# A change to a kernel

A Trainium2 kernel in raw Bass. Each change is traced through the code before it is run; then its result is given, and at the end why.

## The inputs

From the reference program:

~~~python
kernel_name = 'mk_sandwich_d1_jaxref_r4_190b6e'
_drawn_inputs = setup_inputs
def setup_inputs(seed: int=0):
    np.random.seed(seed)
    _w = jnp.asarray
    def _L0_attn_setup():
        import jax, jax.numpy as jnp
        import numpy as np
        H = 16
        def rotate_half(x):
            x1 = x[..., ::2]
            x2 = x[..., 1::2]
            return jnp.concatenate((-x2, x1), axis=-1)
        def rope_cache(n, hd):
            freqs = 10000.0 ** (-jnp.arange(0, hd, 2, dtype=jnp.float32) / hd)
            angles = jnp.arange(n, dtype=jnp.float32)[:, None] * freqs
            sin = jnp.sin(angles)
            cos = jnp.cos(angles)
            sin = jnp.stack([sin, sin], axis=-1).reshape(n, hd)
            cos = jnp.stack([cos, cos], axis=-1).reshape(n, hd)
            return (sin, cos)
        key = jax.random.key(seed)
        k1, k2, k3 = jax.random.split(key, 3)
        dim, inner = (256, 256)
        x = jax.random.normal(k1, (2, 512, dim), dtype=jnp.float32)
        w_qkv = jax.random.normal(k2, (dim, 3 * inner), dtype=jnp.float32) * dim ** (-0.5)
        w_out = jax.random.normal(k3, (inner, dim), dtype=jnp.float32) * inner ** (-0.5)
        b_out = jnp.zeros((dim,), dtype=jnp.float32)
        return {'x': x, 'w_qkv': w_qkv, 'w_out': w_out, 'b_out': b_out}
    _L0_attn_in = _L0_attn_setup()
    def _L0_ffn_setup():
        import jax, jax.numpy as jnp
        import numpy as np
        TOP_K = 2
        key = jax.random.key(seed)
        ks = jax.random.split(key, 7)
        B, L, D, H, E, S = (2, 512, 256, 128, 16, 512)
        s = lambda fan_in: (1.0 / np.sqrt(fan_in)).astype(np.float32)
        return {'x': jax.random.normal(ks[0], (B, L, D), jnp.float32), 'gate_w': jax.random.normal(ks[1], (E, D), jnp.float32) * s(D), 'w1': jax.random.normal(ks[2], (E, H, D), jnp.float32) * s(D), 'w2': jax.random.normal(ks[3], (E, D, H), jnp.float32) * s(H), 'sfc1': jax.random.normal(ks[4], (S, D), jnp.float32) * s(D), 'sfc2': jax.random.normal(ks[5], (S, D), jnp.float32) * s(D), 'sfc3': jax.random.normal(ks[6], (D, S), jnp.float32) * s(S)}
    _L0_ffn_in = _L0_ffn_setup()
    _d = {'L0_attn_x': _L0_attn_in['x'], 'L0_attn_w_qkv': _L0_attn_in['w_qkv'], 'L0_attn_w_out': _L0_attn_in['w_out'], 'L0_attn_b_out': _L0_attn_in['b_out'], 'L0_ffn_gate_w': _L0_ffn_in['gate_w'], 'L0_ffn_w1': _L0_ffn_in['w1'], 'L0_ffn_w2': _L0_ffn_in['w2'], 'L0_ffn_sfc1': _L0_ffn_in['sfc1'], 'L0_ffn_sfc2': _L0_ffn_in['sfc2'], 'L0_ffn_sfc3': _L0_ffn_in['sfc3']}
    _x0 = _d['L0_attn_x']
    _d['L0_attn_x'] = jax.random.normal(jax.random.fold_in(jax.random.key(seed), 1), (8, 512, 256), dtype=_x0.dtype)
    del _x0
    return _d
def setup_inputs(seed=0):
    import zlib
    import numpy as np
    out = dict(_drawn_inputs(seed))
    spreads = {'L0_attn_b_out': (0.0, 0.1)}
    factors = {}
    for name, (base, spread) in spreads.items():
        noise = np.random.default_rng([zlib.crc32(name.encode()), seed]).standard_normal(out[name].shape)
        drawn = base * np.exp(spread * noise) if base else spread * noise
        out[name] = jnp.asarray(drawn.astype(out[name].dtype))
    for name, factor in factors.items():
        out[name] = (out[name] * factor).astype(out[name].dtype)
    return out
~~~

## The kernel

This version passes the check below. Parts that the changes do not touch are left out, as marked.

~~~python
import concourse.bass as bass
from concourse import mybir
from contextlib import ExitStack
B, N, D, H, HD = 8, 512, 256, 16, 16
P = 128
QT = N // P
DC = D // P
GH = 4
NG = H // GH
EPS = 1e-5
F32 = mybir.dt.float32
F32R = mybir.dt.float32r
# ... lines 13 to 17 left out
def attention(nc, ctx, x_in, w_qkv, cos_in, sin_in, ident_in, rows_in, X, O, ident, ident_r):
    def sb(name, shape, dt=F32):
        return ctx.enter_context(nc.sbuf_tensor(name, shape, dt))
    def ps(name, shape):
        return ctx.enter_context(nc.psum_tensor(name, shape, F32))
    def sem(name):
        return ctx.enter_context(nc.semaphore(name))
# ... lines 25 to 42 left out
    qk = [sb(f"qk{i}", [P, QT, 2 * D]) for i in range(2)]
    v_aug = [sb(f"v_aug{i}", [P, QT, H, 2 * HD]) for i in range(2)]
    turned_hi = [sb(f"turned_hi{k}", [P, N], F32R) for k in "qk"]
    turned_lo = [sb(f"turned_lo{k}", [P, N], F32R) for k in "qk"]
# ... lines 47 to 51 left out
    turned = nc.dram_tensor("turned", (2, 2, 2, P, N), F32, kind="Internal").ap()
    negmax = [sb(f"negmax{i}", [P, QT, GH]) for i in range(2)]
    parts = sb("parts", [P, QT * GH, 2])
    part_r = sb("part_r", [P, QT * GH], F32R)
    max_rows = sb("max_rows", [2 * GH, N], F32R)
    o_t = sb("o_t", [P, N])
    rden = sb("rden", [P, QT * GH])
    score = ps("score", [P, 2, N])
    ring = [ps(f"ring{i}", [P, 2, N]) for i in range(2)]
# ... lines 61 to 68 stand in the diff
        sem(x) for x in "var_done rstd_done xn_done xt_ps xth_done xtl_done".split())
    qk_ps, qk_out, v_ps, v_done, rope_part, rope_part_v, rope_sum, qk_done = (
        sem(x) for x in "qk_ps qk_out v_ps v_done rope_part rope_part_v rope_sum qk_done".split())
    turn_ps, high_done, low_done, nat_ps, max_done, nm_hi, nm_done = (
        sem(x) for x in "turn_ps high_done low_done nat_ps max_done nm_hi nm_done".split())
    mt_ps, mt_done, sc_ps, exp_done, av_ps, ot_done, nt_ps, rden_done, on_done = (
        sem(x) for x in "mt_ps mt_done sc_ps exp_done av_ps ot_done nt_ps rden_done on_done".split())
    stored, placed = ([sem(f"{x}{k}") for k in "qk"] for x in ("stored", "placed"))
    max_placed = [sem(f"max_placed{i}") for i in range(2)]
    x_v = x_in.rearrange("b (t p) d -> p (b t) d", p=P)
    w_v = w_qkv.rearrange("(c p) n -> p c n", p=P)
    NGT = B * NG
    FILLS = 20
    LEAD = 14
    ROUNDS = [(G, r) for G in range(-5, NGT) for r in range(8)]
    TAIL = [(NGT, r) for r in range(4)]
    def natural_at(G, r):
        n = G * 8 + r + LEAD
        return (n // 8, n // 4 % 2, n % 4) if 0 <= n < NGT * 8 else None
    def av_at(G, r):
        if r % 2:
# ... lines 90 to 105 stand in the diff
        if (G, r) in FIRST:
            return FIRST[G, r]
        if r == 5:
# ... lines 109 to 120 stand in the diff
        return Gn * 8 + p * 4 + t
    def rope_products(engine, t, a, b, done):
        heads = lambda x: x.rearrange("p (h d) -> p h d", d=HD)
        src = heads(qk_raw[t % 2][:, :])
        c = cos[:, t, :].unsqueeze(1).broadcast_to([P, 2 * H, HD])
        engine.tensor_tensor(heads(a), src, c, ALU.mult).then_inc(done, 1)
        for half in range(2):
            cols = slice(8 * half, 8 * half + 8)
            engine.tensor_tensor(heads(b)[:, :, cols], src[:, :, 1 - half::2],
                                 sin[:, t, cols].unsqueeze(1).broadcast_to([P, 2 * H, 8]), ALU.mult).then_inc(done, 1)
    def wait_placed(engine, J, kind):
        engine.wait_ge(placed[kind], 16 * 6 * (J + 1))
    def operands(G, p):
# ... lines 134 to 148 stand in the diff
                sp.wait_ge(done, J * 2 + kind + 1)
                sp.dma_start(turned[J % 2, kind, part], src[kind][:, :].bitcast(F32)).then_inc(stored[kind], 16)
        def place(J, kind):
            sp.wait_ge(stored[kind], 32 * (J + 1))
            if J >= 3:
                sp.wait_ge(sc_ps, (J - 3) * 32 + 32)
            st = (q_st, k_st)[kind][J % 3]
            for off, part in ((0, 0), (16, 1 - kind), (32, kind)):
                heads = turned[J % 2, kind, part].rearrange("(h a d) n -> a d h n", a=2, d=HD)
                for a in range(2):
                    sp.dma_start(st[64 * a + off:64 * a + off + HD, :, :].bitcast(F32), heads[a]).then_inc(placed[kind], 16)
# ... lines 160 to 167 left out
        for i in range(3):
            for st, rows in ((q_st, zero_rows), (k_st, one_rows)):
                for a in range(2):
                    sp.dma_start(st[i][64 * a + 48:64 * a + 64, :, :].bitcast(F32),
                                 rows[:, :].unsqueeze(1).broadcast_to([HD, 4, N])).then_inc(rows_set, 16)
        sp.wait_ge(rows_set, 16 * 12)
# ... lines 174 to 203 stand in the diff
    def gpsimd_engine(pool):
        nc.gpsimd.memset(halves[:, :], -0.5)
        nc.gpsimd.memset(zero[:, :], 0.0).then_inc(zero_done, 1)
        nc.gpsimd.memset(zero_rows[:, :], 0.0)
        nc.gpsimd.memset(one_rows[:, :], 1.0).then_inc(consts, 1)
        for i in range(2):
            last = nc.gpsimd.memset(v_aug[i][:, :, :, :], 1.0)
        last.then_inc(ones_v, 1)
        pool.wait_ge(ones_v, 1)
        def row_scale(b):
            pool.wait_ge(var_done, b + 1)
# ... lines 215 to 221 stand in the diff
                pool.wait_ge(qk_done, n)
            if b > 1 and t == 0:
                pool.wait_ge(turn_ps, (b - 1) * QT)
# ... lines 225 to 230 stand in the diff
            maxima = negmax[Gn % 2][:, :, :].rearrange("p t i -> p (t i)")
            pool.wait_ge(max_done, Gn * 8 + 8)
            if Gn > 0:
                pool.wait_ge(mt_ps, Gn)
            nc.gpsimd.tensor_copy(part_r[:, :], maxima).then_inc(nm_hi, 1)
            pool.wait_ge(nm_hi, Gn + 1)
            nc.gpsimd.tensor_copy(parts[:, :, 0], part_r[:, :].bitcast(F32)).then_inc(nm_done, 1)
            nc.gpsimd.tensor_tensor(parts[:, :, 1], maxima, part_r[:, :].bitcast(F32), ALU.subtract).then_inc(nm_done, 1)
# ... lines 239 to 262 stand in the diff
                act.wait_ge(xt_ps, b * DC + n + 1)
                if b > 0 and n == 0:
                    act.wait_ge(v_ps, b * 2)
                nc.scalar.copy(xt_hi[:, n, :], bank[:, :]).then_inc(xth_done, 1)
            if what == "qk":
                act.wait_ge(qk_ps, b * QT + n + 1)
                if b * QT + n > 1:
                    act.wait_ge(qk_done, b * QT + n - 1)
                nc.scalar.copy(qk_raw[n % 2][:, :], bank[:, :]).then_inc(qk_out, 1)
            if what == "v":
                act.wait_ge(v_ps, b * 2 + n + 1)
                if b > 1 and n == 0:
# ... lines 275 to 286 stand in the diff
                    act.wait_ge(max_placed[(Gm - 1) % 2], 64 * ((Gm - 1) // 2 + 1))
                nc.scalar.copy(max_rows[:, :], misc[0:2 * GH, :]).then_inc(mt_done, 1)
            elif what != "n":
                a_job(Gm, what, p)
        def out_job(G):
            act.wait_ge(av_ps, G * QT + QT)
            if G > 0:
                act.wait_ge(nt_ps, G)
            nc.scalar.copy(o_t[:, :], av[:, :]).then_inc(ot_done, 1)
        act.wait_ge(tables, 48)
        nc.scalar.copy(ident_r[:, :], ident[:, :]).then_inc(w_hi_done, 1)
        act.wait_ge(w_loaded, 16)
# ... lines 299 to 305 stand in the diff
                before = G * QT + r // 2 - 1
                if before > 0:
                    act.wait_ge(av_ps, before)
                for a in range(2):
                    act.wait_ge(sc_ps, R * 2 + a + 1)
                    nc.scalar.activation(probs[r // 2 % 2][r % 2][:, a, :], score[:, a, :], ACT.Exp,
# ... lines 312 to 316 left out
        out_job(NGT - 1)
    def vector_engine(dve):
        def norm_stats(b, t):
            dve.sem_inc(held, 1)
            nc.vector.bn_stats(stats[:, t, :], X[:, b * QT + t, :]).then_inc(stats_done, 1)
# ... lines 322 to 328 left out
        def norm_apply(b, t):
            if t == 0:
                dve.wait_ge(rstd_done, b + 1)
                if b > 0:
                    dve.wait_ge(qk_done, b * QT)
                if b > 0:
                    dve.wait_ge(xt_ps, b * DC)
            nc.vector.tensor_scalar(xn[:, t, :], X[:, b * QT + t, :], meanvar[:, t, 0:1], rstd[:, t:t + 1],
                                    ALU.subtract, ALU.mult).then_inc(xn_done, 1)
        def xt_low(b, c, bank=misc):
# ... lines 339 to 347 stand in the diff
            if t == 0 and p == 0 and Gn > 1:
                dve.wait_ge(nm_done, (Gn - 1) * 2)
            nc.vector.tensor_reduce(negmax[Gn % 2][:, t, 2 * p:2 * p + 2], ring[t % 2][:, :, :], AX.X, ALU.max,
                                    negate=True).then_inc(max_done, 1)
        def normalise(Gn):
            b, g = Gn // NG, Gn % NG
            dve.wait_ge(nt_ps, Gn + 1)
            if Gn > 0:
                dve.wait_ge(on_done, Gn)
            view = misc[:, :].rearrange("p (t i) -> p t i", i=2 * HD)
            nc.vector.reciprocal(rden[:, :], view[:, :, HD]).then_inc(rden_done, 1)
            dve.wait_ge(rden_done, Gn + 1)
            nc.vector.tensor_tensor(
                O[:, b * QT:(b + 1) * QT, g * GH * HD:(g + 1) * GH * HD].rearrange("p t (i j) -> p t i j", i=GH),
                view[:, :, 0:HD].rearrange("p (t i) j -> p t i j", t=QT),
                rden[:, :].rearrange("p (t i) -> p t i", t=QT).unsqueeze(3).broadcast_to([P, QT, GH, HD]),
                ALU.mult).then_inc(on_done, 1)
        dve.wait_ge(x_first, 16)
        for t in range(QT):
            norm_stats(0, t)
        norm_aggregate(0)
        dve.wait_ge(w_hi_done, 2)
        nc.vector.tensor_tensor(w_lo[:, :, :], w_raw[:, :, :], w_hi[:, :, :].bitcast(F32),
                                ALU.subtract).then_inc(w_split, 1)
        for t in range(QT):
# ... lines 373 to 379 stand in the diff
        dve.wait_ge(tables, 48)
        for t in (1, 3):
            dve.wait_ge(qk_out, t + 1)
            pa, pb = (probs[1][0][:, i, :] for i in range(2))
            rope_products(nc.vector, t, pa, pb, rope_part_v)
            dve.wait_ge(rope_part_v, (t // 2 + 1) * 3)
            nc.vector.tensor_tensor(qk[0][:, t, :], pa, pb, ALU.add).then_inc(rope_sum, 1)
# ... lines 387 to 392 stand in the diff
                before = "n", NGT - 1, 0
            if before and before[0] == "xt":
# ... lines 395 to 412 stand in the diff
        def a_job(b, what, n, bank=misc):
            if what == "xt":
                if n == 0:
                    pe.wait_ge(xn_done, b * QT + QT)
                for t in range(QT):
                    last = nc.tensor.transpose(bank[:, t * P:(t + 1) * P], xn[:, t, n * P:(n + 1) * P], ident[:, :])
                last.then_inc(xt_ps, 1)
                return
            if what == "qk":
                if n == 0:
                    pe.wait_ge(xtl_done, b * DC + DC)
                tiles, cols, width = [n], slice(0, 2 * D), 2 * D
            else:
                tiles, cols, width = [2 * n, 2 * n + 1], slice(2 * D, 3 * D), D
            terms = [(k, t, c, x, w) for k, t in enumerate(tiles) for c in range(DC)
                     for x, w in ((xt_lo, w_hi), (xt_hi, w_lo), (xt_hi, w_hi))]
            for j, (k, t, c, x, w) in enumerate(terms):
                last = nc.tensor.matmul(bank[:, k * width:(k + 1) * width], x[:, c, t * P:(t + 1) * P], w[:, c, cols],
                                        start=j == 0, stop=j == len(terms) - 1, skip_group_check=True)
# ... lines 432 to 438 stand in the diff
                pe.wait_ge(low_done, Gm * 2 + n + 1)
            elif what == "m":
                pe.wait_ge(mt_done, Gm + 1)
            elif what == "n":
                pe.wait_ge(on_done, Gm + 1)
            elif what == "xt":
                pe.wait_ge(xtl_done, Gm * DC + n + 1)
            elif what == "qk":
# ... lines 447 to 462 stand in the diff
                    last = nc.tensor.transpose(misc[0:2 * GH, t * P:(t + 1) * P],
                                               parts[:, t * GH:t * GH + GH, :].rearrange("p i c -> p (i c)"), ident[:, :])
                last.then_inc(mt_ps, 1)
            elif what == "n":
                pe.wait_ge(ot_done, Gm + 1)
                for t in range(QT):
                    last = nc.tensor.transpose(misc[:, t * P:(t + 1) * P], o_t[:, t * P:(t + 1) * P], ident[:, :])
                last.then_inc(nt_ps, 1)
            else:
                a_job(Gm, what, p)
        def natural_scores(Gn, p, t):
            if t == 0:
                for kind in range(2):
                    wait_placed(pe, Gn // 2, kind)
# ... lines 477 to 479 left out
            half = ring[t % 2]
            for a in range(2):
                rows = slice(64 * a, 64 * a + 48)
                last = nc.tensor.matmul(half[:, a, :], q[rows, t * P:(t + 1) * P], k[rows, :],
# ... lines 484 to 491 left out
            q, k = operands(G, p)
            rows = slice(64 * a, 64 * a + 64)
            nc.tensor.matmul(score[:, a, :], k[rows, kt * P:(kt + 1) * P], q[rows, :], start=True, stop=True).then_inc(sc_ps, 1)
        def attend(G, kt):
            b, g = G // NG, G % NG
# ... lines 497 to 502 stand in the diff
                last = nc.tensor.matmul(av[32 * i:32 * i + 32, :], v_aug[b % 2][:, kt, g * GH + i, :],
                                        probs[kt % 2][i // 2][:, i % 2, :], start=kt == 0, stop=kt == QT - 1)
            last.then_inc(av_ps, 1)
        pe.wait_ge(w_hi_done, 2)
        pe.wait_ge(xn_done, QT)
        read_out = {"xt": xtl_done, "qk": qk_out, "v": v_done}
        for job, (what, n) in enumerate(A_JOBS):
            if job == DC:
                pe.wait_ge(w_split, 1)
                pe.wait_ge(xtl_done, DC)
            elif job > DC:
# ... lines 514 to 520 stand in the diff
            if natural_at(G, r):
                natural_scores(*natural_at(G, r))
            if 0 <= G < NGT:
                scores(G, r % 2, r // 2, 1)
            if av_at(G, r):
                attend(*av_at(G, r))
            if misc_at(G, r):
                misc_job(misc_at(G, r))
        attend(NGT - 1, QT - 1)
        misc_job(("n", NGT - 1, 0))
    return sync_engine, gpsimd_engine, scalar_engine, vector_engine, tensor_engine
NT = B * QT
E, HID = 16, 128
# ... lines 534 to 546 left out
def for_rows(engine, row):
    row(0)
    with engine.Fori(1, B) as b:
# ... lines 550 to 564 left out
def feed_forward(nc, ctx, w_out, b_out, gate_t, experts_t, iota_in, upper_in, steps_in, rows128_in, rows_in, rows_out, out, X, O, ident):
    def sb(name, shape, dt=F32):
        return ctx.enter_context(nc.sbuf_tensor(name, shape, dt))
    def sem(name):
        return ctx.enter_context(nc.semaphore(name))
# ... lines 570 to 573 left out
    CHUNK = ALL // B
# ... lines 575 to 601 left out
    def in_row(b):
        return not isinstance(b, int) or 0 <= b < B
    def row_steps(engine, step):
        for s in range(4):
            step(s)
        with engine.Fori(4, B - 1) as s:
            step(s)
        for s in range(B - 1, B + 3):
            step(s)
    with ExitStack() as sub:
        psem = lambda name: sub.enter_context(nc.semaphore("p_" + name))
        sbt = lambda name, shape, dt=F32: sub.enter_context(nc.sbuf_tensor("p_" + name, shape, dt))
        bank = lambda name, shape: sub.enter_context(nc.psum_tensor("p_" + name, shape, F32))
        small_in, small_hi, small_lo = (psem(x) for x in "small_in small_hi small_lo".split())
        raw_in, raw_hi, raw_lo = ([psem(f"{x}{h}") for h in range(2)] for x in ("raw_in", "raw_hi", "raw_lo"))
        flat_s, ta_s, ha_s, la_s, proj_s, bn1_s, ag1_s, var1_s, pow1_s, nmr1_s = (
            psem(x) for x in "flat ta ha la proj bn1 ag1 var1 pow1 nmr1".split())
        z_s, x1_s, bn2_s, ag2_s, var2_s, pow2_s, nmr2_s = (psem(x) for x in "z x1 bn2 ag2 var2 pow2 nmr2".split())
        x2_s, tc_s, keep_s, hc_s, lc_s, gate_s, lt_s, lg_s, chain_s, gap_s, ratio_s, route_s = (
            psem(x) for x in "x2 tc keep hc lc gate lt lg chain gap ratio route".split())
# ... lines 622 to 643 left out
        bank_a = [bank(f"a{c}", [P, N]) for c in range(DC)]
        bank_y = [bank(f"y{c}", [P, 2, D]) for c in range(2)]
        bank_c = [bank(f"c{c}", [P, N]) for c in range(DC)]
        bank_g = bank("g", [P, N])
        bank_l = bank("l", [P, QT, E])
# ... lines 649 to 687 left out
        def scalar(act):
            def split(s, h):
                act.wait_ge(raw_in[h], (s + 1) * 16)
                nc.scalar.copy(portion(s, h, 0), raw[h][:, :].rearrange("p (a r) -> p a r", r=P)).then_inc(raw_hi[h], 1)
            def copy_heads(b):
                if later(b):
                    act.wait_ge(ta_s, b * DC)
                nc.scalar.copy(heads[:, :, :], tiles_of(O, b)).then_inc(flat_s, 1)
            def step(s):
                if in_row(s):
                    for c in range(DC):
# ... lines 699 to 701 left out
                        nc.scalar.copy(ta_hi[:, c, :], bank_a[c][:, :]).then_inc(ha_s, 1)
                b = s - 2
                if in_row(b):
# ... lines 705 to 708 left out
                    for t in range(QT):
                        nc.scalar.activation(x2[:, t, :], one(X, b * QT + t), ACT.Identity,
                                             bias=nmr[1][:, t:t + 1], scale=rstd[1][:, t:t + 1]).then_inc(x2_s, 1)
                b = s - 3
                if in_row(b):
# ... lines 714 to 716 left out
                    nc.scalar.copy(lt[:, :], bank_g[0:E, :]).then_inc(lt_s, 1)
# ... lines 718 to 724 left out
                if in_row(b):
                    for c in range(DC):
# ... lines 727 to 729 left out
                        nc.scalar.copy(tc_hi[:, c, :], bank_c[c][:, :]).then_inc(hc_s, 1)
# ... lines 731 to 735 left out
                if in_row(s):
                    split(s, 0)
                    split(s, 1)
            act.wait_ge(small_in, 80)
            nc.scalar.copy(small_h[:, :], small_raw[:, :]).then_inc(small_hi, 1)
            copy_heads(0)
            row_steps(act, step)
        def vector(dve):
# ... lines 744 to 759 left out
            def step(s):
# ... lines 761 to 779 left out
                if in_row(b):
                    dve.wait_ge(z_s, b * QT + QT)
                    nc.vector.tensor_tensor(tiles_of(X, b), tiles_of(X, b), tiles_of(O, b), ALU.add).then_inc(x1_s, 1)
# ... lines 783 to 788 left out
                if in_row(b):
                    dve.wait_ge(x1_s, b + 1)
                    statistics(1, b, lambda t: one(X, b * QT + t), bn2_s, ag2_s, var2_s)
# ... lines 792 to 814 left out
        def tensor(pe):
            def transposes(banks, src, sem):
                for c in range(DC):
                    for t in range(QT):
                        last = nc.tensor.transpose(banks[c][:, t * P:(t + 1) * P], src[:, t, c * P:(c + 1) * P], ident[:, :])
                    last.then_inc(sem, 1)
# ... lines 821 to 825 left out
            def step(s):
# ... lines 827 to 832 left out
                if in_row(s - 3):
# ... lines 834 to 837 left out
                    for t in range(QT):
                        last = nc.tensor.transpose(bank_l[:, t, :], lt[:, t * P:(t + 1) * P], ident[0:E, 0:E])
                    last.then_inc(lg_s, 1)
                if in_row(s):
                    pe.wait_ge(la_s, s * DC + DC)
                    for k in range(2):
                        if later(s):
                            pe.wait_ge(z_s, s * QT - 2 + 2 * k)
                        for t in (2 * k, 2 * k + 1):
                            cols = slice(t * P, (t + 1) * P)
                            for bias_part in (small_l, small_h):
                                nc.tensor.matmul(bank_y[k][:, t % 2, :], first_row[:, :], bias_part[:, BIAS:BIAS + D],
                                                 start=t % 2 == 0 and bias_part is small_l, stop=False, skip_group_check=True)
# ... lines 851 to 866 left out
    HALF = B // 2
# ... lines 868 to 872 left out
    def shared_expert(stack, name, b0, moved_s, counted_s):
        (flat_s, tr_s, hi_s, lo_s, a_s, g_s, silu_s, h_s, hh_s, hl_s, y_s, out_s) = (
            stack.enter_context(nc.semaphore(f"{name}_{x}")) for x in "flat tr hi lo a g silu h hh hl y out".split())
# ... lines 876 to 882 left out
        class Steps:
            banks, out = bank_y, out_s
            def copy_row(act, r):
                if later(r):
                    act.wait_ge(tr_s, r * DC)
                nc.scalar.copy(flat[:, :, :], tiles_of(O, b0 + r)).then_inc(flat_s, 1)
            def high(act, r):
                for c in range(DC):
# ... lines 891 to 893 left out
                    nc.scalar.copy(t_hi[:, c, :], bank_t[c][:, :]).then_inc(hi_s, 1)
            def silus(act, r, n):
# ... lines 896 to 903 left out
                nc.scalar.copy(h_hi[n % 2][:, :], silu[n % 2][:, :]).then_inc(hh_s, 1)
            def keep(act, r):
# ... lines 906 to 908 left out
                for k in range(2):
                    nc.scalar.copy(O[:, bass.ds((b0 + r) * QT + 2 * k, 2), :].rearrange("p t d -> p (t d)"), bank_y[k][:, :]).then_inc(out_s, 1)
# ... lines 911 to 922 left out
            def transposes(pe, r):
# ... lines 924 to 926 left out
                for c in range(DC):
                    for t in range(QT):
                        last = nc.tensor.transpose(bank_t[c][:, t * P:(t + 1) * P], flat[:, t, c * P:(c + 1) * P], ident[:, :])
# ... lines 930 to 963 left out
    with ExitStack() as sub:
        psem = lambda name: sub.enter_context(nc.semaphore(name))
        sbt = lambda name, shape, dt=F32: sub.enter_context(nc.sbuf_tensor(name, shape, dt))
        in_s, hot_s, const_s, pe_s, chain_s, place_s, moved_s, row_s = (psem("s_" + x) for x in "in hot const pe chain place moved row".split())
# ... lines 968 to 978 left out
        place = sbt("place", [P, NT, E])
# ... lines 980 to 990 left out
        def scalar(act):
# ... lines 992 to 1000 left out
            nc.scalar.copy(upper_r[:, :], upper[:, :]).then_inc(const_s, 1)
# ... lines 1002 to 1013 left out
        def vector(dve):
# ... lines 1015 to 1030 left out
            chain.step(nc.vector.tensor_reduce(end[0][:, :], wide, AX.X, ALU.add))
# ... lines 1032 to 1039 left out
            chain.step(nc.vector.tensor_reduce(owner[:, :], passed[:, :, :], AX.X, ALU.add))
# ... lines 1041 to 1045 left out
            chain.step(nc.vector.tensor_tensor(place[:, :, :], bank_in, base[:, :].unsqueeze(1).broadcast_to([P, NT, E]), ALU.add))
            chain.step(nc.vector.tensor_tensor(place[:, 1:NT, :], place[:, 1:NT, :], run[src][:, 0:NT - 1, :], ALU.add))
            for k in range(2):
                chain.step(nc.vector.tensor_tensor(chosen[k][:, :, :], hot[k][:, :, :], place[:, :, :], ALU.mult))
            for k in range(2):
                chain.step(nc.vector.tensor_reduce(slots[:, :, k], chosen[k][:, :, :], AX.X, ALU.add))
# ... lines 1052 to 1058 left out
        def gpsimd(pool):
            pool.wait_ge(place_s, 1)
            for b in range(B):
# ... lines 1062 to 1065 left out
                if b < HALF or b == B - 1:
# ... lines 1067 to 1069 left out
    with ExitStack() as sub:
        psem = lambda name: sub.enter_context(nc.semaphore(name))
        sbt = lambda name, shape, dt=F32: sub.enter_context(nc.sbuf_tensor(name, shape, dt))
        (xt_s, xhi_s, xlo_s, h_s, pre_s, silu_s, gt_s, ghi_s, glo_s, y_s, yb_s) = (
            psem("m_" + x) for x in "xt xhi xlo h pre silu gt ghi glo y yb".split())
# ... lines 1075 to 1084 left out
        bank = lambda name: [sub.enter_context(nc.psum_tensor(f"m_{name}{i}", [P, D], F32)) for i in range(2)]
        bank_x, bank_h, bank_g, bank_y = bank("bx"), bank("bh"), bank("bg"), bank("by")
# ... lines 1087 to 1108 left out
        def gpsimd(pool):
            def store(four, half):
                pool.wait_ge(yb_s, four * 4 + 4)
                pool.dma_start(out_v[bass.ds(four, 1)].rearrange("a p f d -> p (a f) d"), y[half][:, :, :]).then_inc(store_s[half], 16)
            with pool.Fori(0, TILES // 8) as eight:
                for half in range(2):
                    store(eight * 2 + half, half)
            for half in range(2):
                pool.wait_ge(store_s[half], 16 * (TILES // 8))
        def scalar(act):
            def step(s, i, eight):
# ... lines 1120 to 1124 left out
                if valid(s):
# ... lines 1126 to 1128 left out
                    nc.scalar.copy(x_hi[i % 2][:, :], bank_x[i % 2][:, :]).then_inc(xhi_s, 1)
                if valid(s - 4):
                    j = (i - 4) % 8
                    before = eight if j < 4 else eight - 1
                    act.wait_ge(y_s, s - 3)
                    if j % 4 == 0 and later(before):
                        act.wait_ge(store_s[j // 4], before * 16)
                    nc.scalar.copy(y[j // 4][:, j % 4, :], bank_y[j % 2][:, :]).then_inc(yb_s, 1)
                if valid(s - 2):
# ... lines 1138 to 1140 left out
                    nc.scalar.copy(g_hi[i % 2][:, :], bank_g[i % 2][:, 0:P]).then_inc(ghi_s, 1)
            for_tiles(act, step, 4)
        def vector(dve):
            def step(s, i, eight):
# ... lines 1145 to 1147 left out
                if valid(s - 1):
# ... lines 1149 to 1152 left out
                    nc.vector.tensor_reduce(pre[q][:, :], bank_h[q][:, :].rearrange("p (k r) -> p r k", k=2), AX.X, ALU.add).then_inc(pre_s, 1)
# ... lines 1154 to 1157 left out
        def tensor(pe):
            at_r = [pe.alloc_register(name=f"expert_at{j}") for j in range(8)]
            def step(s, i, eight):
# ... lines 1161 to 1163 left out
                if valid(s):
# ... lines 1165 to 1167 left out
                    for c in range(DC):
                        last = nc.tensor.transpose(bank_x[i % 2][:, c * P:(c + 1) * P], rows[i // 2][:, i % 2, c * P:(c + 1) * P], ident[:, :])
# ... lines 1170 to 1182 left out
                if valid(s - 2):
# ... lines 1184 to 1186 left out
                    nc.tensor.transpose(bank_g[i % 2][:, 0:P], g[i % 2][:, :], ident[:, :]).then_inc(gt_s, 1)
# ... lines 1188 to 1198 left out
    with ExitStack() as sub:
        psem = lambda name: sub.enter_context(nc.semaphore("e_" + name))
        sbt = lambda name, shape, dt=F32: sub.enter_context(nc.sbuf_tensor("e_" + name, shape, dt))
        (sum0_s, sum_s, bn_s, ag_s, var_s, pow_s, nmr_s, z_s, res_s, out_s, held) = (
            psem(x) for x in "sum0 sum bn ag var pow nmr z res out held".split())
# ... lines 1204 to 1212 left out
        def sync(sp):
            def row(b):
                sp.wait_ge(res_s, b + 1)
                sp.dma_start(out_v[:, bass.ds(b * QT, QT), :], tiles_of(X, b)).then_inc(out_s, 16)
            for_rows(sp, row)
            sp.wait_ge(out_s, 16 * B)
        def gpsimd(pool):
# ... lines 1220 to 1224 left out
            for b in range(B):
# ... lines 1226 to 1233 left out
            scale_row(B - 1)
        def scalar(act):
            def normalise(b):
                act.wait_ge(nmr_s, b + 1)
                for t in range(QT):
                    nc.scalar.activation(one(O, b * QT + t), one(O, b * QT + t), ACT.Identity,
                                         bias=nmr[:, t:t + 1], scale=rstd[:, t:t + 1]).then_inc(z_s, 1)
            def pair(j, has_next):
# ... lines 1242 to 1247 left out
                if later(j):
                    normalise(j * 2 - 2)
# ... lines 1250 to 1253 left out
                if later(j):
                    normalise(j * 2 - 1)
# ... lines 1256 to 1259 left out
            normalise(B - 2)
            normalise(B - 1)
# ... lines 1262 to 1264 left out
        def vector(dve):
# ... lines 1266 to 1292 left out
            def residual(b):
                dve.wait_ge(z_s, b * QT + QT)
                nc.vector.tensor_tensor(tiles_of(X, b), tiles_of(X, b), tiles_of(O, b), ALU.add).then_inc(res_s, 1)
# ... lines 1296 to 1329 left out
            scale_of_mean(B - 2)
# ... lines 1331 to 1334 left out
            variances(B - 1)
            residual(B - 2)
            scale_of_mean(B - 1)
            residual(B - 1)
        run_block(nc, sync=sync, gpsimd=gpsimd, scalar=scalar, vector=vector, tensor=tensor)
def transformer_layer(nc, x, w_qkv, w_out, b_out, gate_t, experts_t, cos, sin, ident_in, iota,
                      upper, steps, rows128, rows_in, rows_out, out):
    with ExitStack() as ctx:
        X = ctx.enter_context(nc.sbuf_tensor("X", [P, NT, D], F32))
        O = ctx.enter_context(nc.sbuf_tensor("O", [P, NT, D], F32))
        ident = ctx.enter_context(nc.sbuf_tensor("identity", [P, P], F32))
        ident_r = ctx.enter_context(nc.sbuf_tensor("identity_r", [P, P], F32R))
        with ExitStack() as sub:
            sync, gpsimd, scalar, vector, tensor = attention(nc, sub, x, w_qkv, cos, sin, ident_in, rows_in,
                                                               X, O, ident, ident_r)
            run_block(nc, sync, gpsimd, scalar, vector, tensor)
        with ExitStack() as sub:
            feed_forward(nc, sub, w_out, b_out, gate_t, experts_t, iota, upper, steps,
                         rows128, rows_in, rows_out, out, X, O, ident)
def kernel(L0_attn_x, L0_attn_w_qkv, L0_attn_w_out, L0_attn_b_out, L0_ffn_gate_w, L0_ffn_w1, L0_ffn_w2,
# ... lines 1355 to 1388 left out
    aps = {k: nc.dram_tensor("in_" + k, a.shape, mybir.dt.from_np(a.dtype), kind="ExternalInput").ap()
           for k, a in inputs.items()}
    out = nc.dram_tensor("out", (B, N, D), F32, kind="ExternalOutput").ap()
    rows_in, rows_out = (nc.dram_tensor(name, (TILES * P, D), F32, kind="Internal").ap() for name in ("rows_in", "rows_out"))
# ... lines 1393 to 1395 left out
~~~

## The check

Each version is built for the chip and then run in the instruction-level simulator with its race detector on. The run must end, and the outputs must be finite and agree with the reference within bounds. A version can fail by a data race, a semaphore race, a deadlock, NaN or inf, wrong values, a read of memory that it has not written, or a refusal by the build. The simulator fills memory that was never written with NaN and refuses most reads of bytes that still belong to an earlier tile. The race detector takes semaphore waits and drains, with what follows from them, as order. Queue order serves between TensorE's matmuls and transposes, except in the row-tile case below; on another engine it does not order a compute instruction's write after an earlier compute instruction's read, whatever the distance. It also counts as data races, when nothing orders them, two engines on one PSUM bank and 32-partition quadrant, reads included; two matmuls from different row tiles of one tiling mode into one bank and quadrant; and two Pool instructions in which different Q7 cores both read or both write the same 16 partitions, the cores being counted from each operand's start partition. A wait on an engine's compute instruction covers its earlier compute instructions. Most reads of SBUF or PSUM bytes last written under another tensor's name are refused, padding included.

## Change 1, to the kernel above

~~~diff
--- before.py
+++ after.py
@@ -61,8 +61,8 @@
     av = ps("av", [P, N])
     misc = ps("misc", [P, N])
     held = sem("held")
-    zero_done, filled, x_first, x_rest, w_loaded, tables = (
-        sem(x) for x in "zero_done filled x_first x_rest w_loaded tables".split())
+    zero_done, filled, x_first, x_second, x_rest, w_loaded, tables = (
+        sem(x) for x in "zero_done filled x_first x_second x_rest w_loaded tables".split())
     w_hi_done, w_split, consts, rows_set, ones_v, stats_done, aggr_done = (
         sem(x) for x in "w_hi_done w_split consts rows_set ones_v stats_done aggr_done".split())
     var_done, rstd_done, xn_done, xt_ps, xth_done, xtl_done = (
@@ -90,16 +90,11 @@
             return None
         Ga, kt = (G, r // 2 - 1) if r else (G - 1, QT - 1)
         return (Ga, kt) if 0 <= Ga < NGT else None
-    A_JOBS = [("xt", 0), ("xt", 1), ("qk", 0), ("qk", 1), ("qk", 2), ("v", 0), ("qk", 3), ("v", 1)]
-    FIRST = {(-5, 1): ("turn", 0, 0), (-5, 4): ("turn", 0, 1), (-5, 6): ("turn", 1, 0), (-4, 0): ("turn", 1, 1),
-             (-2, 2): ("xt", 1, 0), (-2, 4): ("xt", 1, 1), (-2, 6): ("qk", 1, 0), (-1, 0): ("qk", 1, 1),
-             (-1, 4): ("qk", 1, 2), (-1, 6): ("qk", 1, 3), (0, 5): ("turn", 2, 0), (0, 7): ("turn", 2, 1),
-             (1, 0): ("turn", 3, 0), (1, 2): ("turn", 3, 1), (0, 4): None, (0, 6): None, (1, 1): ("xt", 2, 0), (1, 4): ("xt", 2, 1),
-             (1, 6): ("qk", 2, 0), (2, 0): ("qk", 2, 1), (2, 2): ("qk", 2, 2), (2, 4): ("qk", 2, 3), (3, 1): None,
-             (3, 2): ("turn", 4, 0)}
-    STEADY = {(0, 0): ("turn", 1), (0, 1): ("v", 0), (0, 2): ("v", 1), (0, 4): ("xt", 0), (0, 6): ("xt", 1),
-              (1, 1): ("qk", 0), (1, 6): ("qk", 1), (2, 0): ("qk", 2), (2, 4): ("qk", 3),
-              (3, 1): ("turn", 0), (3, 4): ("turn", 0), (3, 6): ("turn", 1)}
+    A_JOBS = [("xt", 0), ("xt", 1), ("qk", 0), ("qk", 1), ("qk", 2), ("v", 0), ("qk", 3), ("v", 1), ("turn", 0), ("turn", 1)]
+    FIRST = {(-2, 4): ("turn", 1, 0), (-2, 6): ("turn", 1, 1)}
+    STEADY = {(0, 0): ("v", 4, 0), (0, 1): ("turn", 4, 1), (0, 2): ("v", 4, 1), (0, 4): ("xt", 8, 0), (0, 7): ("xt", 8, 1),
+              (1, 1): ("turn", 3, 2), (1, 7): ("turn", 3, 3), (2, 1): ("qk", 6, 0), (2, 4): ("qk", 6, 1), (2, 7): ("qk", 6, 2),
+              (3, 1): ("qk", 5, 3), (3, 7): ("turn", 5, 0)}
     def misc_at(G, r):
         if r == 3:
             return ("m", G + 1, 0) if 0 <= G + 1 < NGT else None
@@ -109,12 +104,11 @@
             return ("n", G - 1, 0) if G > 0 else None
         if (G % NG, r) not in STEADY:
             return None
-        what, n = STEADY[G % NG, r]
-        if what == "turn":
-            b = (G + 5) // NG
-            return (what, 2 * b + n, int((G % NG, r) in ((0, 0), (3, 4)))) if 2 <= b < B else None
-        b = {"v": G + 4, "xt": G + 8, "qk": G // NG * NG + 8}[what] // NG
-        return (what, b, n) if (1 if what == "v" else 2) <= b < B else None
+        what, ahead, n = STEADY[G % NG, r]
+        b = (G + ahead) // NG
+        if not 1 <= b < B:
+            return None
+        return (what, 2 * b + n // 2, n % 2) if what == "turn" else (what, b, n)
     MISC = [(G, r, misc_at(G, r)) for G, r in ROUNDS if misc_at(G, r)] + [(NGT, 1, ("n", NGT - 1, 0))]
     MISC_BEFORE = {now[2]: before[2] for before, now in zip(MISC, MISC[1:])}
     def number(Gn, p, t):
@@ -134,15 +128,14 @@
         return (st[G // 2 % 3][:, G % 2 * 2 + p, :] for st in (q_st, k_st))
     def norm_at(G):
         b = (G + 9) // NG
-        return 2 if G == 0 else b if G % NG == 3 and 3 <= b < B else None
+        return b if G % NG == 3 and 2 <= b < B else None
     def sync_engine(sp):
         sp.dma_start(X[:, 0:QT, :], x_v[:, 0:QT, :]).then_inc(x_first, 16)
         sp.dma_start(w_raw[:, :, :], w_v).then_inc(w_loaded, 16)
         sp.dma_start(ident[:, :], ident_in).then_inc(tables, 16)
         sp.dma_start(cos[:, :, :], cos_in.rearrange("(t p) d -> p t d", p=P)).then_inc(tables, 16)
         sp.dma_start(sin[:, :, :], sin_in.rearrange("(t p) d -> p t d", p=P)).then_inc(tables, 16)
-        for b in range(1, B):
-            sp.dma_start(X[:, b * QT:(b + 1) * QT, :], x_v[:, b * QT:(b + 1) * QT, :]).then_inc(x_rest, 16)
+        sp.dma_start(X[:, QT:2 * QT, :], x_v[:, QT:2 * QT, :]).then_inc(x_second, 16)
         fill = rows_in.rearrange("(n s p) d -> n p s d", n=FILLS, p=P)
         def store(J, kind):
             for part, (src, done) in enumerate(((turned_hi, high_done), (turned_lo, low_done))):
@@ -174,30 +167,25 @@
         for J in range(2):
             for kind in range(2):
                 store(J, kind)
+            for kind in range(2):
                 place(J, kind)
+            if J == 0:
+                for b in range(2, B):
+                    sp.dma_start(X[:, b * QT:(b + 1) * QT, :], x_v[:, b * QT:(b + 1) * QT, :]).then_inc(x_rest, 16)
         for G in range(-1, NGT):
-            J = G // 2 + 2
-            if G == 0:
-                store(2, 0)
-            if G == 1:
-                store(2, 1)
-                place(2, 0)
-                place(2, 1)
-                store(3, 0)
-                store(3, 1)
-            if G % NG == 3 and 3 < (G + 5) // 2 < NGT // 2:
-                store((G + 5) // 2, 0)
-                store((G + 5) // 2, 1)
-            loading = G > 0 and G % 2 == 0 and J < NGT // 2
-            if loading:
-                place(J, 0)
-            if G % NG == 0 and G > 0 and J + 1 < NGT // 2:
-                store(J + 1, 0)
-                store(J + 1, 1)
+            turn, b = G % NG, (G + NG) // NG
+            if turn < 2 and 1 <= b < B:
+                store(2 * b + turn, 0)
+                store(2 * b + turn, 1)
+            if turn == 2 and 1 <= b < B:
+                place(2 * b + 1, 0)
             if 0 <= G + 1 < NGT:
                 place_maxima(G + 1)
-            if loading:
-                place(J, 1)
+            if turn == 2 and 1 <= b < B:
+                place(2 * b + 1, 1)
+            if turn == 0 and 1 <= b < B:
+                place(2 * b, 0)
+                place(2 * b, 1)
             if 0 <= G < FILLS:
                 sp.dma_start(fill[G], zero[:, :].unsqueeze(1).broadcast_to([P, fill.shape[2], D])).then_inc(filled, 16)
         sp.wait_ge(filled, 16 * FILLS)
@@ -215,7 +203,7 @@
             if b > 0:
                 pool.wait_ge(xn_done, b * QT)
             nc.gpsimd.tensor_tensor(rstd[:, :], vareps[:, :], halves[:, :], ALU.pow).then_inc(rstd_done, 1)
-        def rope(b, t, elsewhere=2):
+        def rotated(b, t):
             n = b * QT + t
             pool.wait_ge(qk_out, n + 1)
             if n > 0:
@@ -225,6 +213,8 @@
             if t == 0 and b > 0:
                 pool.wait_ge(xt_ps, (b + 1) * DC)
             rope_products(nc.gpsimd, t, rope_a, rope_b, rope_part)
+        def rope_add(b, t, elsewhere=2):
+            n = b * QT + t
             pool.wait_ge(rope_part, (n - elsewhere) * 3 + 3)
             nc.gpsimd.tensor_tensor(qk[b % 2][:, t, :], rope_a, rope_b, ALU.add).then_inc(qk_done, 1)
         def max_split(Gn):
@@ -239,24 +229,25 @@
         pool.wait_ge(tables, 48)
         row_scale(0)
         for t in (0, 2):
-            rope(0, t, t // 2)
+            rotated(0, t)
+            rope_add(0, t, t // 2)
         row_scale(1)
-        for G in range(-1, NGT):
-            if G == -1:
-                rope(1, 0)
-                rope(1, 1)
-            if G + 1 < NGT:
+        for G in range(-2, NGT):
+            b = (G + 6) // NG
+            if G % NG == 3 and b < B:
+                rotated(b, 2)
+            if 0 <= G + 1 < NGT:
                 max_split(G + 1)
+            if G % NG == 2 and b < B:
+                for t in range(2):
+                    rotated(b, t)
+                    rope_add(b, t)
+            if G % NG == 3 and b < B:
+                rope_add(b, 2)
+                rotated(b, 3)
+                rope_add(b, 3)
             if norm_at(G) is not None:
                 row_scale(norm_at(G))
-            if G == -1:
-                rope(1, 2)
-                rope(1, 3)
-            b = G // NG + 2
-            if G > 0 and G % NG in (1, 2) and b < B:
-                for t in range(QT):
-                    if (t >= (1 if b == 2 else 2)) == (G % NG == 2):
-                        rope(b, t)
     def scalar_engine(act):
         def a_job(b, what, n, bank=misc):
             if what == "xt":
@@ -275,12 +266,14 @@
                     act.wait_ge(av_ps, (b - 1) * NG * QT)
                 nc.scalar.copy(v_aug[b % 2][:, 2 * n:2 * n + 2, :, 0:HD].rearrange("p t h d -> p (t h) d"),
                                bank[:, :].rearrange("p (h d) -> p h d", d=HD)).then_inc(v_done, 1)
+        def turned_high(J, kind, bank=misc):
+            act.wait_ge(turn_ps, J * 2 + kind + 1)
+            if J > 0:
+                act.wait_ge(stored[kind], 32 * J)
+            nc.scalar.copy(turned_hi[kind][:, :], bank[:, :]).then_inc(high_done, 1)
         def misc_job(what, Gm, p):
             if what == "turn":
-                act.wait_ge(turn_ps, Gm * 2 + p + 1)
-                if Gm > 0:
-                    act.wait_ge(stored[p], 32 * Gm)
-                nc.scalar.copy(turned_hi[p][:, :], misc[:, :]).then_inc(high_done, 1)
+                turned_high(Gm, p)
             elif what == "m":
                 act.wait_ge(mt_ps, Gm + 1)
                 if Gm > 0:
@@ -299,7 +292,10 @@
         nc.scalar.copy(w_hi[:, :, :], w_raw[:, :, :]).then_inc(w_hi_done, 1)
         act.wait_ge(ones_v, 1)
         for job, (what, n) in enumerate(A_JOBS):
-            a_job(0, what, n, (misc, av)[job % 2])
+            if what == "turn":
+                turned_high(0, n, (misc, av)[job % 2])
+            else:
+                a_job(0, what, n, (misc, av)[job % 2])
         for G, r in ROUNDS:
             if G >= 0:
                 R = G * 8 + r
@@ -339,9 +335,9 @@
             dve.wait_ge(xth_done, b * DC + c + 1)
             nc.vector.tensor_tensor(xt_lo[:, c, :], bank[:, :], xt_hi[:, c, :].bitcast(F32),
                                     ALU.subtract).then_inc(xtl_done, 1)
-        def turned_low(J, kind):
+        def turned_low(J, kind, bank=misc):
             dve.wait_ge(high_done, J * 2 + kind + 1)
-            nc.vector.tensor_tensor(turned_lo[kind][:, :], misc[:, :], turned_hi[kind][:, :].bitcast(F32),
+            nc.vector.tensor_tensor(turned_lo[kind][:, :], bank[:, :], turned_hi[kind][:, :].bitcast(F32),
                                     ALU.subtract).then_inc(low_done, 1)
         def row_max(Gn, p, t):
             dve.wait_ge(nat_ps, number(Gn, p, t) + 1)
@@ -373,7 +369,7 @@
             norm_apply(0, t)
         for c in range(DC):
             xt_low(0, c, (misc, av)[c])
-        dve.wait_ge(x_rest, 16 * (B - 1))
+        dve.wait_ge(x_second, 16)
         for t in range(QT):
             norm_stats(1, t)
         norm_aggregate(1)
@@ -387,6 +383,10 @@
             dve.wait_ge(rope_sum, t // 2 + 1)
             dve.wait_ge(qk_done, t)
             dve.sem_inc(qk_done, 1)
+        for kind in range(2):
+            turned_low(0, kind, (misc, av)[kind])
+        for t in range(QT):
+            norm_apply(1, t)
         for G, r in ROUNDS + TAIL:
             before = misc_at(G, r - 1) if r else misc_at(G - 1, 7)
             if (G, r) == (NGT, 2):
@@ -395,18 +395,17 @@
                 xt_low(*before[1:])
             if before and before[0] == "turn":
                 turned_low(*before[1:])
+            if before and before[0] == "n":
+                normalise(before[1])
             if natural_at(G, r):
                 row_max(*natural_at(G, r))
-            if before and before[0] == "n":
-                normalise(before[1])
-            if (G, r) == (-4, 1):
-                for t in range(QT):
-                    norm_apply(1, t)
+            if norm_at(G) == 2 and r == 0:
+                dve.wait_ge(x_rest, 16 * (B - 2))
             if norm_at(G) is not None and r < 4:
                 norm_stats(norm_at(G), r)
             if norm_at(G) is not None and r == 4:
                 norm_aggregate(norm_at(G))
-            if norm_at(G) is not None and r == 6:
+            if norm_at(G) is not None and r == 7:
                 for t in range(QT):
                     norm_apply(norm_at(G), t)
     def tensor_engine(pe):
@@ -432,7 +431,7 @@
             last.then_inc(qk_ps if what == "qk" else v_ps, 1)
         def misc_free(job):
             if job not in MISC_BEFORE:
-                pe.wait_ge(qk_out, QT)
+                pe.wait_ge(low_done, 1)
                 return
             what, Gm, n = MISC_BEFORE[job]
             if what == "turn":
@@ -447,16 +446,18 @@
                 pe.wait_ge(qk_out, Gm * QT + n + 1)
             else:
                 pe.wait_ge(v_done, Gm * 2 + n + 1)
+        def turn_job(J, kind, bank=misc):
+            b, half = J // 2, J % 2
+            pe.wait_ge(qk_done, b * QT + QT)
+            for t in range(QT):
+                last = nc.tensor.transpose(bank[:, t * P:(t + 1) * P], qk[b % 2][:, t, (2 * kind + half) * P:(2 * kind + half + 1) * P],
+                                           ident[:, :])
+            last.then_inc(turn_ps, 1)
         def misc_job(job):
             what, Gm, p = job
             misc_free(job)
             if what == "turn":
-                b, half = Gm // 2, Gm % 2
-                pe.wait_ge(qk_done, b * QT + QT)
-                for t in range(QT):
-                    last = nc.tensor.transpose(misc[:, t * P:(t + 1) * P], qk[b % 2][:, t, (2 * p + half) * P:(2 * p + half + 1) * P],
-                                               ident[:, :])
-                last.then_inc(turn_ps, 1)
+                turn_job(Gm, p)
             elif what == "m":
                 pe.wait_ge(nm_done, Gm * 2 + 2)
                 for t in range(QT):
@@ -497,6 +498,8 @@
             pe.wait_ge(exp_done, G * 16 + kt * 4 + 4)
             if kt == 0:
                 pe.wait_ge(v_done, b * 2 + 2)
+                if G == 0:
+                    pe.wait_ge(low_done, 2)
                 if G > 0:
                     pe.wait_ge(ot_done, G)
             for i in range(GH):
@@ -514,7 +517,10 @@
                 what_before, n_before = A_JOBS[job - 2]
                 if what_before != "xt":
                     pe.wait_ge(read_out[what_before], n_before + 1)
-            a_job(0, what, n, (misc, av)[job % 2])
+            if what == "turn":
+                turn_job(0, n, (misc, av)[job % 2])
+            else:
+                a_job(0, what, n, (misc, av)[job % 2])
         for G, r in ROUNDS:
             if 0 <= G < NGT:
                 scores(G, r % 2, r // 2, 0)
~~~

### Trace

1. The diff, hunk by hunk.
 - Semaphores: `x_second` is new.
 - `A_JOBS` gains `("turn", 0)` and `("turn", 1)`. `FIRST` shrinks to two entries, and `STEADY` becomes triples with an `ahead` count.
 - `misc_at` computes the batch from `ahead` and splits `n` for turns.
 - `norm_at` is reindexed.
 - Sync: row 1 of X signals `x_second`. Rows 2 to 7 signal `x_rest` after `place(0, …)`. The store/place schedule is rewritten.
 - Pool: `rope` is split into `rotated` and `rope_add`, and the G loop starts at -2.
 - ScalarE: `turned_high` takes a bank. The prologue handles turns in `misc` or `av`.
 - VectorE: `turned_low` takes a bank. The wait becomes `x_second`, two prologue turns and `norm_apply(1, t)` are added, and `normalise` moves ahead of `row_max`.
 - TensorE: the first `misc_free` waits `low_done` 1, `turn_job` is factored out, and the first `attend` waits `low_done` 2.

2. Prologue banks. Job 8 (`turn` 0) uses `misc` and job 9 (`turn` 1) uses `av`. Job 8 waits on job 6, `("qk", 3)`, so `qk_out` >= 4. Job 9 waits on job 7, `("v", 1)`, so `v_done` >= 2. Both banks have been read out by then. `turn_job(0, n)` waits `qk_done` >= 4. Pool supplies increments for t = 0 and 2, and VectorE supplies `dve.sem_inc(qk_done, 1)` for t = 1 and 3, chained by `dve.wait_ge(qk_done, t)`. The order is 1, 2, 3, 4, and Pool's t = 2 waits for 2. This closes.

3. Does VectorE reach its turned_low(0, …) without waiting on something later? It waits `x_second` 16, which the SP queue issues without any wait. It then does the stats, the two rope rows and `turned_low(0, kind)`, which waits `high_done` 1 and 2. ScalarE gives those after `turn_ps` 1 and 2. Next, `norm_apply(1, 0)` waits `rstd_done` 2, `qk_done` 4 and `xt_ps` 2. All three arrive, since Pool runs `row_scale(1)` after its two rope rows. This closes.

4. X loads. `x_rest` now gets 16*6 = 96. VectorE waits `16 * (B - 2)` = 96 when `norm_at(G) == 2`, which is G = -1 since (-1+9)//4 = 2. Row 1 is covered by `x_second`. One wait at the full total is sound by the Trainium skill's DMA page, which takes only the full count as landed.

5. The schedule of shared-bank jobs, enumerated from G = -5 with Python's modulus (-5%4 = 3, -4%4 = 0, -3%4 = 1, -2%4 = 2, -1%4 = 3).
 - G = -5: `(3,1)` gives b = 0 and returns None. `(3,7)` gives b = 0, None.
 - G = -4: v and turn give b = 0, None. `(0,4)` gives `("xt", 1, 0)` and `(0,7)` gives `("xt", 1, 1)`.
 - G = -3: turn with ahead 3 gives b = 0, None.
 - G = -2: `(2,1)` with ahead 6 gives b = 4//4 = 1, so `("qk", 1, 0)`. Round 4 would give `("qk", 1, 1)`, but `if (G, r) in FIRST: return FIRST[G, r]` stands before the `STEADY` lookup, and `FIRST` holds `(-2, 4): ("turn", 1, 0)`. Round 6 gives `("turn", 1, 1)`, and round 7 gives `("qk", 1, 2)`.
 - G = -1: round 1 gives `("qk", 1, 3)` from ahead 5, round 3 gives `("m", 0, 0)`, and round 7 gives `("turn", 2, 0)`.
 - G = 0: v(1,0), turn(2,1), v(1,1), xt(2,0), xt(2,1).

6. Is `("qk", 1, 1)` produced anywhere else? The only `STEADY` entry with qk and n = 1 is `(2, 4): ("qk", 6, 1)`. It needs G%4 = 2 and (G+6)//4 = 1, so G = -2 only. `A_JOBS` covers only batch 0. The job is therefore never issued.

7. Run up to that point. xt(1,0) waits `low_done` 1 and `xn_done` 8. ScalarE waits `xt_ps` 3 and `v_ps` 2. xt(1,1) waits `xtl_done` 3. qk(1,0) waits `xtl_done` 4 and brings `qk_ps` to 5. ScalarE waits 5, then `qk_done` >= 3, copies, and `qk_out` becomes 5. turn(1,0) waits `qk_out` 5 and `qk_done` 4, giving `turn_ps` 3. ScalarE waits `stored[0]` 32, given by `store(0, 0)`. turn(1,1) waits `low_done` 3. qk(1,2) waits `low_done` 4 and issues its matmuls.

8. Counts at qk(1,2). `qk_ps` had 4 from batch 0 and 1 from qk(1,0), and this job makes it 6. ScalarE, in the misc job of (-2, 7), executes `act.wait_ge(qk_ps, b * QT + n + 1)` with b = 1, n = 2, which is 7. TensorE must issue another qk job to reach 7. Its next is qk(1,3) at (-1, 1), where `misc_free` finds qk(1,2) before it and waits `qk_out` >= 7. `qk_out` is 5 and only ScalarE raises it, after its own wait on 7. ScalarE and TensorE wait on each other.

9. Could something else release it? `qk_ps` is raised only by `last.then_inc(qk_ps …)` in TensorE's `a_job`, and `qk_out` only in ScalarE's `a_job`. Pool at G = -2 has b = 1 and calls `rotated(1, 0)` (`qk_out` >= 5, passes), then `rotated(1, 1)`, which waits `qk_out` >= 6 and also stops. VectorE later stops on work from the halted engines, such as `rstd_done` 3. The cycle is certain and does not depend on timing.

10. Is there a race before that point? Natural scores from (-2, 2) wait `placed` for J = 0. SP gives it: `store(0, …)` waits `high_done` and `low_done` 1 and 2, and `place` waits `stored` 32. Rewriting `turned_hi` at J = 1 waits `stored[kind]` 32, so both parts have left. `turned_low(1, kind)` follows `high_done`, which carries that wait. `misc` goes to xt(1,0) only after `low_done` 1, given after both ScalarE and VectorE read it. `xt_hi` for batch 1 is rewritten after `v_ps` 2, and `xt_lo` is rewritten behind `xth_done`, so the batch 0 matmuls are covered. `probs[1][0]`, the rope scratch, is not touched by Exp before G = 0. No unordered pair shows up in the printed lines.

11. Remaining places, briefly. `low_done` 2 before the first `attend` covers `av` after the prologue turn. Turn order in steady state is J = 2b kinds 0, 1, then J = 2b+1 kinds 0, 1, which matches the `turn_ps` counts. `normalise` before `row_max` keeps its waits. One extra semaphore is small growth. None of this restores the lost job.

12. Weighing. The fault is the collision at (-2, 4): the `FIRST` entry for turn(1,0) displaces qk(1,1), leaving `qk_ps` at 6 where 7 is awaited. It is met before any `scores` call of group 0 and on every schedule. The forecast is a deadlock, with ScalarE on `qk_ps` >= 7 and TensorE on `qk_out` >= 7.

Verdict before the run: it deadlocks (chance of passing: 2 in 100).

### Result

The version deadlocked.

~~~text
DeadlockException: Deadlock detected!
simulate(): machine quiescent with 18 timeline(s) still parked — deadlock:
  Core 0: ACT waits for PE, PE waits for ACT.
  The program has branches, so an instruction said to be still to come may never run.
  Core 0: ACT is stuck at I-1127 (EventSemaphore, just before kernel.py:262): qk_ps (Sem121) is 6 and must be >= 7. PE I-3973 (Matmult, kernel.py:429) would add 1, but comes 5 instructions after I-3968, where PE is stuck; 24 more instructions would add to it.
  Core 0: PE is stuck at I-3968 (Matmult, kernel.py:429): qk_out (Sem122) is 5 and must be >= 7. ACT I-1128 (TensorCopy, kernel.py:262) would add 1, but comes 1 instruction after I-1127, where ACT is stuck; 25 more instructions would add to it.
  Core 0: PL
~~~

## Trying a fix

Steps 5 to 8 found this fault: ACT is parked on `qk_ps` 6 of 7 and PE on `qk_out` 5 of 7 because `("qk", 1, 1)` is lost. The `FIRST` turn needs an empty round; `(-2, 2)` is one, and `(-2, 6)` displaces nothing. The message is cut at "PL".

~~~diff
--- before.py
+++ after.py
@@ -92,5 +92,5 @@
         return (Ga, kt) if 0 <= Ga < NGT else None
     A_JOBS = [("xt", 0), ("xt", 1), ("qk", 0), ("qk", 1), ("qk", 2), ("v", 0), ("qk", 3), ("v", 1), ("turn", 0), ("turn", 1)]
-    FIRST = {(-2, 4): ("turn", 1, 0), (-2, 6): ("turn", 1, 1)}
+    FIRST = {(-2, 2): ("turn", 1, 0), (-2, 6): ("turn", 1, 1)}
     STEADY = {(0, 0): ("v", 4, 0), (0, 1): ("turn", 4, 1), (0, 2): ("v", 4, 1), (0, 4): ("xt", 8, 0), (0, 7): ("xt", 8, 1),
               (1, 1): ("turn", 3, 2), (1, 7): ("turn", 3, 3), (2, 1): ("qk", 6, 0), (2, 4): ("qk", 6, 1), (2, 7): ("qk", 6, 2),
~~~

The order becomes qk(1,0), turn(1,0), qk(1,1), turn(1,1), qk(1,2), qk(1,3), so `qk_ps` reaches 8 in step with ScalarE's waits and Pool's rows. The moved turn still follows `natural_scores(0, 0, 0)` and its `placed` wait. The same list drives every engine, and no memory is added. The main risk is a race in the rewritten steady schedule, which the deadlock hid; the later rounds look closed in the printed lines. Chance of passing: 79 in 100.

The patched version passed the check.

The run confirms that moving one `FIRST` key cures the fault: all four batch 1 qk jobs are issued, no order is added, and nothing of the change is given up. No other printed place needs mending. The forecast's "The same list drives every engine" is false: TensorE and VectorE ask `misc_at` in the printed lines (ScalarE's call of `misc_job` stands in left-out lines), while SP and Pool follow their own schedules. The patched version was not run on a chip.

## Why change 1 failed

The rule comes from the code: the waits number the jobs absolutely, so every job must be issued, and a key of `FIRST` must not hide a job of `STEADY` that is issued nowhere else. Before the change, `FIRST` itself listed the four qk jobs of batch 1 and of batch 2, and `STEADY` gave qk only from batch 3. A chip would hang too (not run): the Trainium skill's page on debugging hangs names unsatisfiable waits as a cause.

The trace in hindsight. Steps 5 to 8 decided it, and they hold, except that step 5's list for G = 0 leaves out `("m", 1, 0)` at round 3, which TensorE does not reach.

Step 9 is false in a side remark: VectorE stops on "such as `rstd_done` 3". That wait belongs to (-1, 7). TensorE halts at (-1, 1) after natural score number 7, so VectorE halts earlier, at (-1, 2), in `row_max` for (1, 0, 0), waiting for `nat_ps` >= 9.

Step 10's finding of no race agrees with both runs: the printed part of the failing run's message names only the deadlock, and the patched version keeps the same prologue and shows no second fault.

To carry over. When a job schedule is an override table consulted before a periodic one, list the jobs round by round, check that no override key hides a periodic job that is still needed, and compare the running count with each absolute wait.
